# A change to a kernel

A Trainium2 kernel in Tile for eight cores. Each change is traced through the code before it is run; then its result is given, and at the end why.

## The inputs

From the reference program:

~~~python
kernel_name = 'mk_adj_ffn_d1_adj_256_4eeb09'
def setup_float32(seed: int = 0):
    np.random.seed(seed)
    _w = jnp.asarray
    def _rec_inputs():
        import jax
        import jax.numpy as jnp
        _gk = jax.random.key(0)
        x = -0.001003 + 1 * jax.random.normal(jax.random.fold_in(_gk, 1), (3327, 256), jnp.float32)
        _w = (1.0 + jnp.arange(3327, dtype=jnp.float32)) ** -0.5
        _w = _w / _w.mean()
        _pij = jnp.clip(0.00240457 * _w[:, None] * _w[None, :], 0.0, 1.0)
        _a = jax.random.uniform(jax.random.fold_in(_gk, 2), (3327, 3327)) < _pij
        _a = jnp.logical_or(_a, jnp.eye(3327, dtype=bool))
        _af = _a.astype(jnp.float32)
        adj = _af
        return x, adj
    x, adj = _rec_inputs()
    def _L0_gnn_setup():
        import jax, jax.numpy as jnp
        import numpy as np
        N = 6144
        H = 4
        D = 64
        IN_F = 256
        OUT_F = 256
        ALPHA = 0.2
        LN_EPS = 1e-05
        ADJ_P = 0.005
        key = jax.random.key(0)
        k1, k2, k3, k4 = jax.random.split(key, 4)
        x = jax.random.normal(k1, (N, IN_F), dtype=jnp.float32)
        u = jax.random.uniform(k2, (N, N))
        adj = (u < ADJ_P).astype(jnp.float32)
        adj = jnp.maximum(adj, jnp.eye(N, dtype=jnp.float32))
        lim_W = 1.414 * np.sqrt(6.0 / (IN_F + OUT_F))
        W = jax.random.uniform(k3, (IN_F, OUT_F), minval=-lim_W, maxval=lim_W, dtype=jnp.float32)
        lim_a = 1.414 * np.sqrt(6.0 / (2 * D + 1))
        a = jax.random.uniform(k4, (2 * D, 1), minval=-lim_a, maxval=lim_a, dtype=jnp.float32)
        gamma = jnp.ones((OUT_F,), dtype=jnp.float32)
        beta = jnp.zeros((OUT_F,), dtype=jnp.float32)
        return {'x': x, 'adj': adj, 'W': W, 'a': a, 'gamma': gamma, 'beta': beta}
    _L0_gnn_all = _L0_gnn_setup()
    _L0_gnn_in = {k: v for k, v in _L0_gnn_all.items() if k in ('W', 'a', 'gamma', 'beta', )}
    del _L0_gnn_all
    def _L0_ffn_setup():
        import jax, jax.numpy as jnp
        import numpy as np
        D_MODEL = 256
        N_EXPERTS = 16
        HIDDEN = 512
        SCALE = 0.02
        key = jax.random.key(0)
        ks = jax.random.split(key, 5)
        x = jax.random.normal(ks[0], (4, 8192, D_MODEL), dtype=jnp.float32)
        gate_w = jax.random.normal(ks[1], (D_MODEL, N_EXPERTS), dtype=jnp.float32) * SCALE
        gate_b = jnp.zeros((N_EXPERTS,), dtype=jnp.float32)
        w1 = jax.random.normal(ks[2], (N_EXPERTS, D_MODEL, HIDDEN), dtype=jnp.float32) * SCALE
        w2 = jax.random.normal(ks[3], (N_EXPERTS, D_MODEL, HIDDEN), dtype=jnp.float32) * SCALE
        w3 = jax.random.normal(ks[4], (N_EXPERTS, HIDDEN, D_MODEL), dtype=jnp.float32) * SCALE
        return {'x': x, 'gate_w': gate_w, 'gate_b': gate_b, 'w1': w1, 'w2': w2, 'w3': w3}
    _L0_ffn_all = _L0_ffn_setup()
    _L0_ffn_in = {k: v for k, v in _L0_ffn_all.items() if k in ('gate_w', 'gate_b', 'w1', 'w2', 'w3', )}
    del _L0_ffn_all
    return {
        "x": x,
        "adj": adj,
        "L0_gnn_W": _L0_gnn_in["W"],
        "L0_gnn_a": _L0_gnn_in["a"],
        "L0_gnn_gamma": _L0_gnn_in["gamma"],
        "L0_gnn_beta": _L0_gnn_in["beta"],
        "L0_ffn_gate_w": _L0_ffn_in["gate_w"],
        "L0_ffn_gate_b": _L0_ffn_in["gate_b"],
        "L0_ffn_w1": _L0_ffn_in["w1"],
        "L0_ffn_w2": _L0_ffn_in["w2"],
        "L0_ffn_w3": _L0_ffn_in["w3"],
    }
def setup_inputs():
    return {k: jnp.asarray(v).astype(jnp.bfloat16) for k, v in setup_float32(0).items()}
~~~

## The kernel

This version passes the check below.

~~~python
import concourse.bass as bass
import concourse.tile as tile
from concourse import masks, mybir
from concourse.libnrt import PhysicalAddress
from concourse.replica_groups import get_dma_mask_from_physical, logical_to_physical_core_id
BF = mybir.dt.bfloat16
F32 = mybir.dt.float32
I32 = mybir.dt.int32
U32 = mybir.dt.uint32
OP = mybir.AluOpType
AF = mybir.ActivationFunctionType
AX = mybir.AxisListType
N = 3327
D = 256
TOK = 416
CH = 104
NT = 4
NJ = 13
XJ = (4, 4, 4, 1)
EARLY = 6
NE = 16
CAP = 32
HID = 512
EPS = 1e-5
ROOT_ENGINES = 4
def to_root(tc, cc, sem, every, mine):
    for arm in tc.SwitchCoreId([mybir.EngineType.Pool], n=128):
        rank = arm.logical % 8
        if rank == 0:
            cc.wait_entry_barrier(synchronizes=[every[:]])
            cc.wait_inc(sem, 7 * ROOT_ENGINES, acquire=[every[:]])
            continue
        root = logical_to_physical_core_id(arm.logical - rank)
        pa = PhysicalAddress.from_phys(root)
        mask = get_dma_mask_from_physical(arm.pa.phys, root)
        engines = [e for e in range(16) if mask >> e & 1]
        picked = engines[:ROOT_ENGINES]
        cc.remote_dma(
            every[:, rank], mine[:], remote_sem=sem, pid=pa.pnc, routing_id=pa.rid,
            dma_engine_mask=sum(1 << e for e in picked),
        )
def input_shard_spec():
    return {}
def kernel(tc, ins, outs):
    nc = tc.nc
    out = outs[0]
    x, adj = ins["x"], ins["adj"]
    pid = nc.partition_id([mybir.EngineType.SP, mybir.EngineType.Pool])
    row0 = nc.s_assert_within(
        pid * TOK - pid // 7, 0, N - TOK,
        skip_runtime_bounds_check_because="pid is in range(8), so row0 is at most 7 * 416 - 1",
    )
    with tc.sbuf_pool(name="big", bufs=1) as big, tc.sbuf_pool(name="wk", bufs=2) as wk, tc.psum_pool(
        name="ps", bufs=1
    ) as ps:
        def bank(tag, bufs=1, dtype=F32):
            n = 512 if dtype == F32 else 1024
            return ps.tile([128, n], dtype, name="b" + tag, tag=tag, bufs=bufs)
        dum = big.tile([1, 1], F32, name="dum")
        nc.vector.memset(dum[:], 0.0)
        nc.scalar.activation(dum[:], dum[:], AF.Silu)
        A = [big.tile([CH, N + 1], BF, name=f"A{t}") for t in range(NT)]
        X = [big.tile([128, nj, 2, D], BF, name=f"X{i}") for i, nj in enumerate(XJ)]
        xown = big.tile([CH, NT, D], BF, name="xown")
        w1 = [big.tile([128, 2, 2, HID], BF, name=f"w1_{g}") for g in range(8)]
        w2 = [big.tile([128, 2, 2, HID], BF, name=f"w2_{g}") for g in range(8)]
        w3 = [big.tile([128, 2, 4, D], BF, name=f"w3_{g}") for g in range(8)]
        Wg = big.tile([128, 2, D], BF, name="Wg")
        gw = big.tile([128, 2, NE], BF, name="gw")
        gb = big.tile([1, NE], BF, name="gb")
        gam = big.tile([CH, D], BF, name="gam")
        bet = big.tile([CH, D], BF, name="bet")
        nc.vector.memset(X[3][96:128], 0.0)
        for t in range(NT):
            nc.vector.memset(A[t][:, N : N + 1], 0.0)
        def load_adj(t):
            nc.sync.dma_start(out=A[t][:96, :N], in_=adj[bass.ds(row0 + CH * t, 96), :])
            nc.sync.dma_start(out=A[t][96:CH, :N], in_=adj[bass.ds(row0 + CH * t + 96, 8), :])
        for i in range(3):
            nc.sync.dma_start(
                out=X[i][:],
                in_=x[1024 * i : 1024 * (i + 1), :].rearrange("(j p k) d -> p j (k d)", p=128, k=2),
            )
        nc.gpsimd.dma_start(
            out=X[3][:112, 0], in_=x[3072:3296, :].rearrange("(p k) d -> p k d", k=2)
        )
        nc.gpsimd.dma_start(
            out=X[3][112:127, 0], in_=x[3296:3326, :].rearrange("(p k) d -> p k d", k=2)
        )
        nc.gpsimd.dma_start(out=X[3][127:128, 0, 0], in_=x[3326:3327, :])
        nc.gpsimd.dma_start(out=xown[:], in_=x[bass.ds(row0, TOK), :].rearrange("(t p) d -> p t d", p=CH))
        nc.gpsimd.dma_start(out=Wg[:], in_=ins["L0_gnn_W"].rearrange("(c p) d -> p c d", p=128))
        nc.gpsimd.dma_start(out=gw[:], in_=ins["L0_ffn_gate_w"].rearrange("(c p) e -> p c e", p=128))
        nc.gpsimd.dma_start(out=gb[:], in_=ins["L0_ffn_gate_b"][None, :])
        nc.gpsimd.dma_start(out=gam[:], in_=ins["L0_gnn_gamma"][:].partition_broadcast(CH))
        nc.gpsimd.dma_start(out=bet[:], in_=ins["L0_gnn_beta"][:].partition_broadcast(CH))
        for t in range(NT):
            load_adj(t)
        for g in range(8):
            e = slice(2 * g, 2 * g + 2)
            nc.sync.dma_start(out=w1[g][:], in_=ins["L0_ffn_w1"][e].rearrange("e (c p) h -> p e c h", p=128))
            nc.sync.dma_start(out=w2[g][:], in_=ins["L0_ffn_w2"][e].rearrange("e (c p) h -> p e c h", p=128))
            nc.sync.dma_start(out=w3[g][:], in_=ins["L0_ffn_w3"][e].rearrange("e (c p) h -> p e c h", p=128))
        ident = big.tile([128, 128], BF, name="ident")
        masks.make_identity(nc, ident[:])
        ident4 = big.tile([CH, CH], F32, name="ident4")
        nc.vector.tensor_copy(ident4[:], ident[:CH, :CH])
        triu = big.tile([CH, CH], BF, name="triu")
        nc.gpsimd.memset(triu[:], 1.0)
        nc.gpsimd.affine_select(
            out=triu[:], in_=triu[:], compare_op=OP.is_gt, fill=0.0, base=0, pattern=[[1, CH]], channel_multiplier=-1
        )
        cen = big.tile([128, 2, 128], BF, name="cen")
        nc.gpsimd.memset(cen[:], -1.0 / D)
        nc.vector.tensor_add(cen[:, 0, :], cen[:, 0, :], ident[:])
        slot = big.tile([CH, CAP], F32, name="slot")
        nc.gpsimd.iota(
            slot[:], pattern=[[1, CAP]], base=-128, channel_multiplier=0, allow_small_or_imprecise_dtypes=True
        )
        iexp = big.tile([CH, NE], F32, name="iexp")
        nc.gpsimd.iota(
            iexp[:], pattern=[[1, NE]], base=0, channel_multiplier=0, allow_small_or_imprecise_dtypes=True
        )
        ones = big.tile([1, CH], BF, name="ones")
        nc.vector.memset(ones[:], 1.0)
        onec = big.tile([CH, 1], BF, name="onec")
        nc.vector.memset(onec[:], 1.0)
        nhalf = big.tile([128, 2], F32, name="nhalf")
        nc.vector.memset(nhalf[:], -0.5)
        Wc = big.tile([128, 2, D], BF, name="Wc")
        for m in range(2):
            pw = bank("C")
            for k in range(2):
                nc.tensor.matmul(
                    pw[:, :D], lhsT=cen[:, 0 if k == m else 1, :], rhs=Wg[:, k, :], start=k == 0, stop=k == 1
                )
            nc.vector.tensor_copy(Wc[:, m, :], pw[:, :D])
        xpb = big.tile([CH, NT, D], F32, name="xpb")
        xeT = big.tile([128, 2, NE, NT, CAP], BF, name="xeT")
        junk = xeT[:CH].rearrange("p c e t s -> p (c e t s)")[:, : N + 1]
        deg = big.tile([CH, NT], F32, name="deg")
        MT = [big.tile([128, NJ, 2 * CH], F32, name=f"MT{h}") for h in range(2)]
        def mask(t):
            nc.vector.tensor_scalar(A[t][:], A[t][:], 0.0, None, op0=OP.is_gt)
        def degree(t):
            nc.scalar.activation(junk, A[t][:], AF.Copy, accum_out=deg[:, t : t + 1])
        def transposes(h, vec):
            for gi, j0 in enumerate(range(0, NJ, 2)):
                nj = min(2, NJ - j0)
                pt = bank("A", 2)
                pv = pt[:, : 2 * 2 * CH].rearrange("p (j n) -> p j n", j=2)
                for j in range(j0, j0 + nj):
                    for q in range(2):
                        nc.tensor.transpose(
                            pv[:, j - j0, q * CH : (q + 1) * CH],
                            A[2 * h + q][:].bitcast(F32)[:, j * 128 : (j + 1) * 128],
                            ident4[:],
                        )
                if gi in vec:
                    nc.vector.tensor_copy(MT[h][:, j0 : j0 + nj, :], pv[:, :nj, :])
                else:
                    nc.scalar.copy(MT[h][:, j0 : j0 + nj, :], pv[:, :nj, :])
        def rsqrt(y, v, n):
            t = wk.tile([128, n], F32, name="rsq_t")
            nc.vector.tensor_scalar(t[:].bitcast(I32), v.bitcast(I32), 1, None, op0=OP.logical_shift_right)
            nc.vector.tensor_scalar(
                y.bitcast(I32), t[:].bitcast(I32), -1.0, float(0x5F3759DF), op0=OP.mult, op1=OP.add
            )
            for _ in range(3):
                nc.vector.tensor_tensor(t[:], y, y, OP.mult)
                nc.vector.tensor_tensor(t[:], t[:], v, OP.mult)
                nc.vector.tensor_scalar(t[:], t[:], -0.5, 1.5, op0=OP.mult, op1=OP.add)
                nc.vector.tensor_tensor(y, y, t[:], OP.mult)
        def stats(b):
            pieces = (2 * b, 2 * b + 1)
            cols = [(i, j, k) for i in pieces for j in range(XJ[i]) for k in range(2)]
            n = len(cols)
            st = big.tile([128, n, 6], F32, name=f"xst{b}")
            for c, (i, j, k) in enumerate(cols):
                nc.vector.bn_stats(st[:, c, :], X[i][:, j, k, :])
            dm = wk.tile([128, n], F32, name="xdm")
            ve = wk.tile([128, n], F32, name="xve")
            xr = big.tile([128, n], F32, name=f"xr{b}")
            nc.vector.tensor_sub(dm[:], st[:, :, 1], st[:, :, 4])
            nc.vector.scalar_tensor_tensor(dm[:], dm[:], 0.25, dm[:], op0=OP.mult, op1=OP.mult)
            nc.vector.tensor_add(ve[:], st[:, :, 2], st[:, :, 5])
            nc.vector.tensor_scalar(ve[:], ve[:], 1.0 / D, EPS, op0=OP.mult, op1=OP.add)
            nc.vector.tensor_add(ve[:], ve[:], dm[:])
            rsqrt(xr[:], ve[:], n)
            for c, (i, j, k) in enumerate(cols):
                eng = nc.gpsimd if c % 4 == 3 else nc.vector
                eng.tensor_scalar(
                    X[i][:, j, k, :], X[i][:, j, k, :], xr[:, c : c + 1], 1.0, op0=OP.mult, op1=OP.mult
                )
        yTs = big.tile([128, 2, TOK], BF, name="yTs")
        xn = big.tile([CH, NT, D], BF, name="xn")
        x2 = big.tile([CH, NT, D], F32, name="x2")
        posM = big.tile([CH, NT, NE], F32, name="posM")
        Gm = big.tile([CH, NT, NE], F32, name="Gm")
        cnt = big.tile([1, NT, NE], F32, name="cnt")
        def aggregate(h):
            mt = MT[h][:].bitcast(BF).rearrange("p j (n k) -> p j n k", k=2)
            py = [bank(f"D{f}") for f in range(2)]
            for j in range(NJ):
                for k in range(2):
                    for f in range(2):
                        nc.tensor.matmul(
                            py[f][:, : 2 * CH],
                            lhsT=X[j // 4][:, j % 4, k, f * 128 : (f + 1) * 128],
                            rhs=mt[:, j, :, k],
                            start=j == 0 and k == 0,
                            stop=j == NJ - 1 and k == 1,
                        )
            nc.vector.tensor_copy(yTs[:, 0, h * 2 * CH : (h + 1) * 2 * CH], py[0][:, : 2 * CH])
            nc.scalar.copy(yTs[:, 1, h * 2 * CH : (h + 1) * 2 * CH], py[1][:, : 2 * CH])
        def layer(h):
            ts = (2 * h, 2 * h + 1)
            tt = slice(2 * h, 2 * h + 2)
            ph = [bank("D2"), bank("D3")]
            mv = wk.tile([CH, 2, 2], F32, name="mv")
            for q, t in enumerate(ts):
                for f in range(2):
                    nc.tensor.matmul(
                        ph[q][:CH, :D], lhsT=yTs[:, f, t * CH : (t + 1) * CH], rhs=Wc[:, f, :],
                        start=f == 0, stop=f == 1,
                    )
                st = wk.tile([CH, 6], F32, name="st")
                nc.vector.bn_stats(st[:], ph[q][:CH, :D])
                nc.vector.bn_aggr(mv[:, q, :], st[:])
            ve = wk.tile([CH, 2], F32, name="ve")
            rs = wk.tile([CH, 2], F32, name="rs")
            nc.vector.tensor_add(ve[:], mv[:, :, 1], deg2[:, tt])
            nc.gpsimd.tensor_tensor(rs[:], ve[:], nhalf[:CH, :], OP.pow)
            mv2 = wk.tile([CH, 2, 2], F32, name="mv2")
            for q, t in enumerate(ts):
                t1 = wk.tile([CH, D], F32, name="t1")
                nc.vector.scalar_tensor_tensor(
                    t1[:], ph[q][:CH, :D], mv[:, q, 0:1], gam[:], op0=OP.subtract, op1=OP.mult
                )
                nc.vector.scalar_tensor_tensor(
                    x2[:, t, :], t1[:], rs[:, q : q + 1], xpb[:, t, :], op0=OP.mult, op1=OP.add
                )
                st2 = wk.tile([CH, 6], F32, name="st2")
                nc.vector.bn_stats(st2[:], x2[:, t, :])
                nc.vector.bn_aggr(mv2[:, q, :], st2[:])
            ve2 = wk.tile([CH, 2], F32, name="ve2")
            rs2 = wk.tile([CH, 2], F32, name="rs2")
            nc.vector.tensor_scalar(ve2[:], mv2[:, :, 1], EPS, None, op0=OP.add)
            nc.gpsimd.tensor_tensor(rs2[:], ve2[:], nhalf[:CH, :], OP.pow)
            for q, t in enumerate(ts):
                nc.vector.tensor_scalar(
                    xn[:, t, :], x2[:, t, :], mv2[:, q, 0:1], rs2[:, q : q + 1], op0=OP.subtract, op1=OP.mult
                )
            pt = bank("C", 1, BF)
            ptv = pt[:, : 4 * CH].rearrange("p (q c n) -> p q c n", q=2, c=2)
            for q, t in enumerate(ts):
                for c in range(2):
                    nc.tensor.transpose(ptv[:, q, c, :], xn[:, t, c * 128 : (c + 1) * 128], ident[:CH, :CH])
            xnT = wk.tile([128, 2, 2, CH], BF, name="xnT")
            nc.vector.tensor_copy(xnT[:], ptv)
            pl = bank("C")
            plv = pl[:CH, : 2 * NE].rearrange("p (q e) -> p q e", q=2)
            for q in range(2):
                nc.tensor.matmul(plv[:, q, :], lhsT=ones[:], rhs=gb[:], start=True, stop=False)
                for c in range(2):
                    nc.tensor.matmul(plv[:, q, :], lhsT=xnT[:, q, c, :], rhs=gw[:, c, :], start=False, stop=c == 1)
            lg = wk.tile([CH, 2, NE], F32, name="lg")
            nc.vector.tensor_copy(lg[:], plv)
            v8 = wk.tile([CH, 2, 8], F32, name="v8")
            i8 = wk.tile([CH, 2, 8], U32, name="i8")
            for q in range(2):
                nc.vector.max(v8[:, q, :], lg[:, q, :])
            for q in range(2):
                nc.vector.max_index(i8[:, q, :], v8[:, q, :], lg[:, q, :])
            i2 = wk.tile([CH, 2, 2], F32, name="i2")
            nc.vector.tensor_copy(i2[:], i8[:, :, 0:2])
            df = wk.tile([CH, 2], F32, name="df")
            nc.vector.tensor_sub(df[:], v8[:, :, 0], v8[:, :, 1])
            th = wk.tile([CH, 2], F32, name="th")
            nc.scalar.activation(th[:], df[:], AF.Tanh, scale=0.5)
            oh = wk.tile([CH, 2, 2, NE], F32, name="oh")
            nc.vector.tensor_tensor(
                oh[:],
                i2[:, :, :, None].to_broadcast([CH, 2, 2, NE]),
                iexp[:, None, None, :].to_broadcast([CH, 2, 2, NE]),
                OP.is_equal,
            )
            mk = wk.tile([CH, 2, NE], BF, name="mk")
            nc.vector.tensor_add(mk[:], oh[:, :, 0, :], oh[:, :, 1, :])
            pr = bank("C")
            prv = pr[:CH, : 2 * NE].rearrange("p (q e) -> p q e", q=2)
            nc.tensor.matmul(prv, lhsT=triu[:], rhs=mk[:], start=True, stop=True)
            nc.vector.scalar_tensor_tensor(posM[:, tt, :], mk[:], -128.0, prv, op0=OP.mult, op1=OP.add)
            gt = wk.tile([CH, 2, 2], F32, name="gt")
            nc.vector.tensor_scalar(gt[:, :, 0], th[:], 0.5, 0.5, op0=OP.mult, op1=OP.add)
            nc.vector.tensor_scalar(gt[:, :, 1], th[:], -0.5, 0.5, op0=OP.mult, op1=OP.add)
            nc.gpsimd.tensor_tensor(oh[:], oh[:], gt[:, :, :, None].to_broadcast([CH, 2, 2, NE]), OP.mult)
            nc.gpsimd.tensor_tensor(Gm[:, tt, :], oh[:, :, 0, :], oh[:, :, 1, :], OP.add)
            pc = bank("C")
            pcv = pc[:1, : 2 * NE].rearrange("p (q e) -> p q e", q=2)
            nc.tensor.matmul(pcv, lhsT=onec[:], rhs=mk[:], start=True, stop=True)
            nc.vector.tensor_copy(cnt[:, tt, :], pcv)
        def slots(t):
            nc.vector.tensor_tensor(
                P[:, t],
                posM[:, t, :, None].to_broadcast([CH, NE, CAP]),
                slot[:, None, :].to_broadcast([CH, NE, CAP]),
                OP.is_equal,
            )
            nc.gpsimd.tensor_tensor(G[:, t], P[:, t], Gm[:, t, :, None].to_broadcast([CH, NE, CAP]), OP.mult)
        def dispatch(t):
            for c in range(2):
                pd = bank("A", 2)
                nc.tensor.matmul(
                    pd[:], lhsT=xn[:, t, c * 128 : (c + 1) * 128], rhs=P[:, t].rearrange("p e s -> p (e s)"),
                    start=True, stop=True,
                )
                src = pd[:].rearrange("p (e s) -> p e s", e=NE)
                if c == 0:
                    nc.vector.tensor_copy(xeT[:, c, :, t, :], src)
                else:
                    nc.scalar.copy(xeT[:, c, :, t, :], src)
        def gtrans(q):
            pg = bank("C")
            for i in range(4):
                for t in range(NT):
                    nc.tensor.matmul(
                        pg[32 * t : 32 * t + 32, i * CH : (i + 1) * CH],
                        lhsT=G[:, t, 4 * q + i, :],
                        rhs=ident[:CH, :CH],
                        start=True, stop=True, tile_position=(0, 32 * t), skip_group_check=True,
                    )
            nc.scalar.copy(GT[:, 4 * q : 4 * q + 4, :], pg[:, : 4 * CH].rearrange("p (i n) -> p i n", i=4))
        def up(e, part=None, hd=None):
            g, i = e // 2, e % 2
            t0, nt = (0, NT) if part is None else (2 * part, 2)
            n = nt * CAP
            xs = [xeT[:, c, e, t0 : t0 + nt].rearrange("p t s -> p (t s)") for c in range(2)]
            if part is None:
                p1 = bank("A", 2)[:].rearrange("p (m s) -> p m s", m=4)
            else:
                pa = bank("A", 2)[:].rearrange("p (u m s) -> p u m s", u=2, m=4)
                p1 = pa[:, 0]
            for m in range(4):
                for c in range(2):
                    nc.tensor.matmul(
                        p1[:, m, :], lhsT=w1[g][:, i, c, m * 128 : (m + 1) * 128], rhs=xs[c],
                        start=c == 0, stop=c == 1,
                    )
            sl = wk.tile([128, 4, 128], BF, name="sl")
            nc.scalar.activation(sl[:, :, :n], p1, AF.Silu)
            p2 = bank("B")[:].rearrange("p (m s) -> p m s", m=4) if part is None else pa[:, 1]
            for m in range(4):
                for c in range(2):
                    nc.tensor.matmul(
                        p2[:, m, :], lhsT=w2[g][:, i, c, m * 128 : (m + 1) * 128], rhs=xs[c],
                        start=c == 0, stop=c == 1,
                    )
            if hd is None:
                hd = wk.tile([128, 4, 128], BF, name="hd")
            nc.vector.tensor_tensor(hd[:, :, t0 * CAP : t0 * CAP + n], p2, sl[:, :, :n], OP.mult)
            return hd
        def down(e, hd):
            g, i = e // 2, e % 2
            p3 = bank("C")
            for m in range(4):
                nc.tensor.matmul(p3[:, :D], lhsT=hd[:, m, :], rhs=w3[g][:, i, m, :], start=m == 0, stop=m == 3)
            y = wk.tile([128, D], BF, name="y")
            if e % 2 == 0:
                nc.vector.tensor_copy(y[:], p3[:, :D])
            else:
                nc.scalar.copy(y[:], p3[:, :D])
            return y
        def combine(e, y, acc):
            for t in range(NT):
                nc.tensor.matmul(
                    acc[t][:CH, :D],
                    lhsT=GT[32 * t : 32 * t + 32, e, :],
                    rhs=y[32 * t : 32 * t + 32, :],
                    start=e == 0, stop=e == NE - 1, tile_position=(32 * t, 0),
                )
        def experts(early):
            acc = [bank(f"D{t}") for t in range(NT)]
            hds, ys = {}, {}
            for e in range(NE + 2):
                if e < NE:
                    hds[e] = up(e, 1, early[e]) if e in early else up(e)
                if 0 <= e - 1 < NE:
                    ys[e - 1] = down(e - 1, hds.pop(e - 1))
                if 0 <= e - 2 < NE:
                    combine(e - 2, ys.pop(e - 2), acc)
            return acc
        def absorb(acc, t, dst):
            nc.vector.tensor_add(dst, x2[:, t, :], acc[t][:CH, :D])
        for t in range(NT):
            nc.gpsimd.tensor_add(xpb[:, t, :], xown[:, t, :], bet[:])
        stats(0)
        mask(0)
        degree(0)
        mask(1)
        degree(1)
        transposes(0, (0, 3))
        stats(1)
        aggregate(0)
        mask(2)
        mask(3)
        transposes(1, (1, 4))
        aggregate(1)
        degree(2)
        degree(3)
        deg2 = big.tile([CH, NT], F32, name="deg2")
        for h in range(2):
            hs = slice(2 * h, 2 * h + 2)
            nc.vector.scalar_tensor_tensor(deg2[:, hs], deg[:, hs], EPS, deg[:, hs], op0=OP.mult, op1=OP.mult)
        P = big.tile([CH, NT, NE, CAP], BF, name="P", tag="A0")
        G = big.tile([CH, NT, NE, CAP], BF, name="G", tag="A1")
        layer(0)
        for t in (0, 1):
            slots(t)
            dispatch(t)
        layer(1)
        for t in (2, 3):
            slots(t)
            dispatch(t)
        hdE = big.tile([128, EARLY, 4, 128], BF, name="hdE", tag="MT0")
        early = {e: hdE[:, e] for e in range(EARLY)}
        for e in early:
            up(e, 0, early[e])
        GT = big.tile([128, NE, CH], BF, name="GT", tag="X1")
        for q in range(4):
            gtrans(q)
        every = big.tile([CH, 8, NT, D], BF, name="every", tag="MT1")
        nc.gpsimd.memset(every[:].rearrange("p r t d -> p (r t d)").bitcast(F32), 0.0)
        acc = experts(early)
        cmax = big.tile([1, 1], F32, name="cmax")
        nc.vector.reduce_max(cmax[:], cnt[:].rearrange("p t e -> p (t e)"), axis=AX.X)
        cmi = big.tile([1, 1], I32, name="cmi")
        nc.vector.tensor_copy(cmi[:], cmax[:])
        nmax = nc.values_load(cmi[:1, :1], min_val=0, max_val=CH, skip_runtime_bounds_check_because="a count of the tokens of one chunk")
        for t in range(NT):
            absorb(acc, t, x2[:, t, :])
        with tc.If(nmax > CAP):
            with tc.For_i(1, (nmax + (CAP - 1)) // CAP, 1):
                nc.vector.tensor_scalar(slot[:], slot[:], float(CAP), None, op0=OP.add)
                for t in range(NT):
                    slots(t)
                    dispatch(t)
                for q in range(4):
                    gtrans(q)
                acc2 = experts({})
                for t in range(NT):
                    absorb(acc2, t, x2[:, t, :])
        mine = big.tile([CH, NT, D], BF, name="mine", tag="X0")
        nc.vector.tensor_copy(mine[:], x2[:])
        with tc.collective(replica_groups=[list(range(8))], shared_outs=[every[:]], sems=1) as cc:
            (recv,) = cc.sems
            to_root(tc, cc, recv, every, mine)
        nc.scalar.dma_start(out=out[:TOK, :].rearrange("(t p) d -> p t d", p=CH), in_=mine[:])
        for r in range(1, 7):
            nc.sync.dma_start(
                out=out[r * TOK : (r + 1) * TOK, :].rearrange("(t p) d -> p t d", p=CH), in_=every[:, r]
            )
        nc.sync.dma_start(
            out=out[7 * TOK + CH - 1 : N, :].rearrange("(t p) d -> p t d", p=CH), in_=every[:, 7, 1:]
        )
        nc.scalar.dma_start(out=out[7 * TOK : 7 * TOK + CH - 1, :], in_=every[1:, 7, 0])
~~~

## The check

Each version is built for the chip and then run in the instruction-level simulator with its race detector on. The run must end, and the outputs must be finite and agree with the reference within bounds. A version can fail by a data race, a semaphore race, a deadlock, NaN or inf, wrong values, a read of memory that it has not written, or a refusal by the build. The simulator fills memory that was never written with NaN and refuses most reads of bytes that still belong to an earlier tile. Tile gives a tile its slot at its first write; tiles of one tag take their slots in the order in which the code first writes them, while other ready work may be reordered; a deadlock over slots is found when the kernel is built. The race detector takes semaphore waits and drains, with what follows from them, as order. Queue order serves between TensorE's matmuls and transposes, except in the row-tile case below; on another engine it does not order a compute instruction's write after an earlier compute instruction's read, whatever the distance. It also counts as data races, when nothing orders them, two engines on one PSUM bank and 32-partition quadrant, reads included; two matmuls from different row tiles of one tiling mode into one bank and quadrant; and two Pool instructions in which different Q7 cores both read or both write the same 16 partitions, the cores being counted from each operand's start partition. A wait on an engine's compute instruction covers its earlier compute instructions. Most reads of SBUF or PSUM bytes last written under another tensor's name are refused, padding included.

## Change 1, to the kernel above

~~~diff
--- before.py
+++ after.py
@@ -17,28 +17,31 @@
 NT = 4
 NJ = 13
 XJ = (4, 4, 4, 1)
-EARLY = 6
+ACT_COLS = (2, 3, 2, 1)
 NE = 16
 CAP = 32
 HID = 512
 EPS = 1e-5
-ROOT_ENGINES = 4
-def to_root(tc, cc, sem, every, mine):
+def root_mask(base, rank):
+    return get_dma_mask_from_physical(
+        logical_to_physical_core_id(base + rank), logical_to_physical_core_id(base)
+    )
+def to_root(tc, cc, every, mine):
     for arm in tc.SwitchCoreId([mybir.EngineType.Pool], n=128):
         rank = arm.logical % 8
+        base = arm.logical - rank
         if rank == 0:
-            cc.wait_entry_barrier(synchronizes=[every[:]])
-            cc.wait_inc(sem, 7 * ROOT_ENGINES, acquire=[every[:]])
+            cc.wait_entry_barrier(synchronizes=[e[:] for e in every])
+            n = sum(root_mask(base, r).bit_count() for r in range(1, 8))
+            for t in range(NT):
+                cc.wait_inc(cc.sems[t], n, acquire=[every[t][:]])
             continue
-        root = logical_to_physical_core_id(arm.logical - rank)
-        pa = PhysicalAddress.from_phys(root)
-        mask = get_dma_mask_from_physical(arm.pa.phys, root)
-        engines = [e for e in range(16) if mask >> e & 1]
-        picked = engines[:ROOT_ENGINES]
-        cc.remote_dma(
-            every[:, rank], mine[:], remote_sem=sem, pid=pa.pnc, routing_id=pa.rid,
-            dma_engine_mask=sum(1 << e for e in picked),
-        )
+        pa = PhysicalAddress.from_phys(logical_to_physical_core_id(base))
+        for t in range(NT):
+            cc.remote_dma(
+                every[t][:, rank], mine[t][:], remote_sem=cc.sems[t], pid=pa.pnc, routing_id=pa.rid,
+                dma_engine_mask=root_mask(base, rank),
+            )
 def input_shard_spec():
     return {}
 def kernel(tc, ins, outs):
@@ -81,13 +84,13 @@
                 out=X[i][:],
                 in_=x[1024 * i : 1024 * (i + 1), :].rearrange("(j p k) d -> p j (k d)", p=128, k=2),
             )
-        nc.gpsimd.dma_start(
+        nc.scalar.dma_start(
             out=X[3][:112, 0], in_=x[3072:3296, :].rearrange("(p k) d -> p k d", k=2)
         )
-        nc.gpsimd.dma_start(
+        nc.scalar.dma_start(
             out=X[3][112:127, 0], in_=x[3296:3326, :].rearrange("(p k) d -> p k d", k=2)
         )
-        nc.gpsimd.dma_start(out=X[3][127:128, 0, 0], in_=x[3326:3327, :])
+        nc.scalar.dma_start(out=X[3][127:128, 0, 0], in_=x[3326:3327, :])
         nc.gpsimd.dma_start(out=xown[:], in_=x[bass.ds(row0, TOK), :].rearrange("(t p) d -> p t d", p=CH))
         nc.gpsimd.dma_start(out=Wg[:], in_=ins["L0_gnn_W"].rearrange("(c p) d -> p c d", p=128))
         nc.gpsimd.dma_start(out=gw[:], in_=ins["L0_ffn_gate_w"].rearrange("(c p) e -> p c e", p=128))
@@ -100,6 +103,8 @@
             e = slice(2 * g, 2 * g + 2)
             nc.sync.dma_start(out=w1[g][:], in_=ins["L0_ffn_w1"][e].rearrange("e (c p) h -> p e c h", p=128))
             nc.sync.dma_start(out=w2[g][:], in_=ins["L0_ffn_w2"][e].rearrange("e (c p) h -> p e c h", p=128))
+        for g in range(8):
+            e = slice(2 * g, 2 * g + 2)
             nc.sync.dma_start(out=w3[g][:], in_=ins["L0_ffn_w3"][e].rearrange("e (c p) h -> p e c h", p=128))
         ident = big.tile([128, 128], BF, name="ident")
         masks.make_identity(nc, ident[:])
@@ -136,62 +141,80 @@
                 )
             nc.vector.tensor_copy(Wc[:, m, :], pw[:, :D])
         xpb = big.tile([CH, NT, D], F32, name="xpb")
-        xeT = big.tile([128, 2, NE, NT, CAP], BF, name="xeT")
-        junk = xeT[:CH].rearrange("p c e t s -> p (c e t s)")[:, : N + 1]
+        xeT = [big.tile([128, 2, NE, 2, CAP], BF, name=f"xeT{h}") for h in range(2)]
+        HN = (N + 1) // 2
+        junk = xeT[1][:CH].rearrange("p c e t s -> p (c e t s)")[:, :HN]
         deg = big.tile([CH, NT], F32, name="deg")
+        degp = big.tile([CH, NT, 2], F32, name="degp")
         MT = [big.tile([128, NJ, 2 * CH], F32, name=f"MT{h}") for h in range(2)]
         def mask(t):
             nc.vector.tensor_scalar(A[t][:], A[t][:], 0.0, None, op0=OP.is_gt)
         def degree(t):
-            nc.scalar.activation(junk, A[t][:], AF.Copy, accum_out=deg[:, t : t + 1])
-        def transposes(h, vec):
-            for gi, j0 in enumerate(range(0, NJ, 2)):
-                nj = min(2, NJ - j0)
-                pt = bank("A", 2)
-                pv = pt[:, : 2 * 2 * CH].rearrange("p (j n) -> p j n", j=2)
+            for i in range(2):
+                nc.scalar.activation(
+                    junk, A[t][:, i * HN : (i + 1) * HN], AF.Copy, accum_out=degp[:, t, i : i + 1]
+                )
+        def transposes(t, vec):
+            h, q = t // 2, t % 2
+            for gi, j0 in enumerate(range(0, NJ, 4)):
+                nj = min(4, NJ - j0)
+                pt = bank("A", 3)
+                pv = pt[:, : 4 * CH].rearrange("p (j n) -> p j n", j=4)
                 for j in range(j0, j0 + nj):
-                    for q in range(2):
-                        nc.tensor.transpose(
-                            pv[:, j - j0, q * CH : (q + 1) * CH],
-                            A[2 * h + q][:].bitcast(F32)[:, j * 128 : (j + 1) * 128],
-                            ident4[:],
-                        )
+                    nc.tensor.transpose(
+                        pv[:, j - j0, :], A[t][:].bitcast(F32)[:, j * 128 : (j + 1) * 128], ident4[:]
+                    )
+                dst = MT[h][:, j0 : j0 + nj, q * CH : (q + 1) * CH]
                 if gi in vec:
-                    nc.vector.tensor_copy(MT[h][:, j0 : j0 + nj, :], pv[:, :nj, :])
+                    nc.vector.tensor_copy(dst, pv[:, :nj, :])
                 else:
-                    nc.scalar.copy(MT[h][:, j0 : j0 + nj, :], pv[:, :nj, :])
+                    nc.scalar.copy(dst, pv[:, :nj, :])
         def rsqrt(y, v, n):
             t = wk.tile([128, n], F32, name="rsq_t")
             nc.vector.tensor_scalar(t[:].bitcast(I32), v.bitcast(I32), 1, None, op0=OP.logical_shift_right)
             nc.vector.tensor_scalar(
                 y.bitcast(I32), t[:].bitcast(I32), -1.0, float(0x5F3759DF), op0=OP.mult, op1=OP.add
             )
-            for _ in range(3):
-                nc.vector.tensor_tensor(t[:], y, y, OP.mult)
+            for _ in range(2):
+                nc.vector.scalar_tensor_tensor(t[:], y, -0.5, y, op0=OP.mult, op1=OP.mult)
                 nc.vector.tensor_tensor(t[:], t[:], v, OP.mult)
-                nc.vector.tensor_scalar(t[:], t[:], -0.5, 1.5, op0=OP.mult, op1=OP.add)
-                nc.vector.tensor_tensor(y, y, t[:], OP.mult)
+                nc.vector.scalar_tensor_tensor(y, t[:], 1.5, y, op0=OP.add, op1=OP.mult)
         def stats(b):
-            pieces = (2 * b, 2 * b + 1)
-            cols = [(i, j, k) for i in pieces for j in range(XJ[i]) for k in range(2)]
-            n = len(cols)
-            st = big.tile([128, n, 6], F32, name=f"xst{b}")
-            for c, (i, j, k) in enumerate(cols):
+            vcols, acols = [], []
+            for i in (2 * b, 2 * b + 1):
+                cs = [(i, j, k) for j in range(XJ[i]) for k in range(2)]
+                vcols += cs[: len(cs) - ACT_COLS[i]]
+                acols += cs[len(cs) - ACT_COLS[i] :]
+            nv, na = len(vcols), len(acols)
+            n = nv + na
+            st = big.tile([128, nv, 6], F32, name=f"xst{b}")
+            sa = big.tile([128, na], F32, name=f"xsa{b}")
+            sb = big.tile([128, na], F32, name=f"xsb{b}")
+            for c, (i, j, k) in enumerate(vcols):
                 nc.vector.bn_stats(st[:, c, :], X[i][:, j, k, :])
-            dm = wk.tile([128, n], F32, name="xdm")
+            for c, (i, j, k) in enumerate(acols):
+                for func, acc in ((AF.Square, sb), (AF.Identity, sa)):
+                    jk = wk.tile([128, D], BF, name="jk")
+                    nc.scalar.activation(jk[:], X[i][:, j, k, :], func, accum_out=acc[:, c : c + 1])
+            dm = wk.tile([128, nv], F32, name="xdm")
             ve = wk.tile([128, n], F32, name="xve")
             xr = big.tile([128, n], F32, name=f"xr{b}")
             nc.vector.tensor_sub(dm[:], st[:, :, 1], st[:, :, 4])
-            nc.vector.scalar_tensor_tensor(dm[:], dm[:], 0.25, dm[:], op0=OP.mult, op1=OP.mult)
-            nc.vector.tensor_add(ve[:], st[:, :, 2], st[:, :, 5])
+            nc.vector.tensor_add(ve[:, :nv], st[:, :, 2], st[:, :, 5])
+            nc.vector.scalar_tensor_tensor(dm[:], dm[:], D / 4, dm[:], op0=OP.mult, op1=OP.mult)
+            nc.vector.scalar_tensor_tensor(sa[:], sa[:], -1.0 / D, sa[:], op0=OP.mult, op1=OP.mult)
+            nc.vector.tensor_add(ve[:, :nv], ve[:, :nv], dm[:])
+            nc.vector.tensor_add(ve[:, nv:], sa[:], sb[:])
             nc.vector.tensor_scalar(ve[:], ve[:], 1.0 / D, EPS, op0=OP.mult, op1=OP.add)
-            nc.vector.tensor_add(ve[:], ve[:], dm[:])
             rsqrt(xr[:], ve[:], n)
-            for c, (i, j, k) in enumerate(cols):
-                eng = nc.gpsimd if c % 4 == 3 else nc.vector
-                eng.tensor_scalar(
-                    X[i][:, j, k, :], X[i][:, j, k, :], xr[:, c : c + 1], 1.0, op0=OP.mult, op1=OP.mult
-                )
+            for c, (i, j, k) in enumerate(vcols + acols):
+                xc, r = X[i][:, j, k, :], xr[:, c : c + 1]
+                if c % 4 == 3:
+                    nc.gpsimd.tensor_scalar(xc, xc, r, 1.0, op0=OP.mult, op1=OP.mult)
+                elif c % 4 == 1 and c < 12:
+                    nc.scalar.activation(xc, xc, AF.Identity, scale=r)
+                else:
+                    nc.vector.tensor_scalar(xc, xc, r, 1.0, op0=OP.mult, op1=OP.mult)
         yTs = big.tile([128, 2, TOK], BF, name="yTs")
         xn = big.tile([CH, NT, D], BF, name="xn")
         x2 = big.tile([CH, NT, D], F32, name="x2")
@@ -232,13 +255,14 @@
             nc.vector.tensor_add(ve[:], mv[:, :, 1], deg2[:, tt])
             nc.gpsimd.tensor_tensor(rs[:], ve[:], nhalf[:CH, :], OP.pow)
             mv2 = wk.tile([CH, 2, 2], F32, name="mv2")
+            t1 = wk.tile([CH, 2, D], F32, name="t1")
+            for q in range(2):
+                nc.vector.scalar_tensor_tensor(
+                    t1[:, q, :], ph[q][:CH, :D], mv[:, q, 0:1], gam[:], op0=OP.subtract, op1=OP.mult
+                )
             for q, t in enumerate(ts):
-                t1 = wk.tile([CH, D], F32, name="t1")
                 nc.vector.scalar_tensor_tensor(
-                    t1[:], ph[q][:CH, :D], mv[:, q, 0:1], gam[:], op0=OP.subtract, op1=OP.mult
-                )
-                nc.vector.scalar_tensor_tensor(
-                    x2[:, t, :], t1[:], rs[:, q : q + 1], xpb[:, t, :], op0=OP.mult, op1=OP.add
+                    x2[:, t, :], t1[:, q, :], rs[:, q : q + 1], xpb[:, t, :], op0=OP.mult, op1=OP.add
                 )
                 st2 = wk.tile([CH, 6], F32, name="st2")
                 nc.vector.bn_stats(st2[:], x2[:, t, :])
@@ -264,14 +288,12 @@
                 nc.tensor.matmul(plv[:, q, :], lhsT=ones[:], rhs=gb[:], start=True, stop=False)
                 for c in range(2):
                     nc.tensor.matmul(plv[:, q, :], lhsT=xnT[:, q, c, :], rhs=gw[:, c, :], start=False, stop=c == 1)
-            lg = wk.tile([CH, 2, NE], F32, name="lg")
-            nc.vector.tensor_copy(lg[:], plv)
             v8 = wk.tile([CH, 2, 8], F32, name="v8")
             i8 = wk.tile([CH, 2, 8], U32, name="i8")
             for q in range(2):
-                nc.vector.max(v8[:, q, :], lg[:, q, :])
+                nc.vector.max(v8[:, q, :], plv[:, q, :])
             for q in range(2):
-                nc.vector.max_index(i8[:, q, :], v8[:, q, :], lg[:, q, :])
+                nc.vector.max_index(i8[:, q, :], v8[:, q, :], plv[:, q, :])
             i2 = wk.tile([CH, 2, 2], F32, name="i2")
             nc.vector.tensor_copy(i2[:], i8[:, :, 0:2])
             df = wk.tile([CH, 2], F32, name="df")
@@ -292,14 +314,14 @@
             nc.tensor.matmul(prv, lhsT=triu[:], rhs=mk[:], start=True, stop=True)
             nc.vector.scalar_tensor_tensor(posM[:, tt, :], mk[:], -128.0, prv, op0=OP.mult, op1=OP.add)
             gt = wk.tile([CH, 2, 2], F32, name="gt")
-            nc.vector.tensor_scalar(gt[:, :, 0], th[:], 0.5, 0.5, op0=OP.mult, op1=OP.add)
-            nc.vector.tensor_scalar(gt[:, :, 1], th[:], -0.5, 0.5, op0=OP.mult, op1=OP.add)
+            nc.gpsimd.tensor_scalar(gt[:, :, 0], th[:], 0.5, 0.5, op0=OP.mult, op1=OP.add)
+            nc.gpsimd.tensor_scalar(gt[:, :, 1], th[:], -0.5, 0.5, op0=OP.mult, op1=OP.add)
             nc.gpsimd.tensor_tensor(oh[:], oh[:], gt[:, :, :, None].to_broadcast([CH, 2, 2, NE]), OP.mult)
             nc.gpsimd.tensor_tensor(Gm[:, tt, :], oh[:, :, 0, :], oh[:, :, 1, :], OP.add)
             pc = bank("C")
             pcv = pc[:1, : 2 * NE].rearrange("p (q e) -> p q e", q=2)
             nc.tensor.matmul(pcv, lhsT=onec[:], rhs=mk[:], start=True, stop=True)
-            nc.vector.tensor_copy(cnt[:, tt, :], pcv)
+            nc.scalar.copy(cnt[:, tt, :], pcv)
         def slots(t):
             nc.vector.tensor_tensor(
                 P[:, t],
@@ -310,16 +332,16 @@
             nc.gpsimd.tensor_tensor(G[:, t], P[:, t], Gm[:, t, :, None].to_broadcast([CH, NE, CAP]), OP.mult)
         def dispatch(t):
             for c in range(2):
-                pd = bank("A", 2)
+                pd = bank("A", 3)
                 nc.tensor.matmul(
                     pd[:], lhsT=xn[:, t, c * 128 : (c + 1) * 128], rhs=P[:, t].rearrange("p e s -> p (e s)"),
                     start=True, stop=True,
                 )
                 src = pd[:].rearrange("p (e s) -> p e s", e=NE)
                 if c == 0:
-                    nc.vector.tensor_copy(xeT[:, c, :, t, :], src)
+                    nc.vector.tensor_copy(xeT[t // 2][:, c, :, t % 2, :], src)
                 else:
-                    nc.scalar.copy(xeT[:, c, :, t, :], src)
+                    nc.scalar.copy(xeT[t // 2][:, c, :, t % 2, :], src)
         def gtrans(q):
             pg = bank("C")
             for i in range(4):
@@ -331,40 +353,29 @@
                         start=True, stop=True, tile_position=(0, 32 * t), skip_group_check=True,
                     )
             nc.scalar.copy(GT[:, 4 * q : 4 * q + 4, :], pg[:, : 4 * CH].rearrange("p (i n) -> p i n", i=4))
-        def up(e, part=None, hd=None):
+        def up(e, h):
             g, i = e // 2, e % 2
-            t0, nt = (0, NT) if part is None else (2 * part, 2)
-            n = nt * CAP
-            xs = [xeT[:, c, e, t0 : t0 + nt].rearrange("p t s -> p (t s)") for c in range(2)]
-            if part is None:
-                p1 = bank("A", 2)[:].rearrange("p (m s) -> p m s", m=4)
-            else:
-                pa = bank("A", 2)[:].rearrange("p (u m s) -> p u m s", u=2, m=4)
-                p1 = pa[:, 0]
+            xs = [xeT[h][:, c, e].rearrange("p t s -> p (t s)") for c in range(2)]
+            pu = bank("A", 3)[:].rearrange("p (u m s) -> p u m s", u=2, m=4)
+            for u, w in enumerate((w1, w2)):
+                for m in range(4):
+                    for c in range(2):
+                        nc.tensor.matmul(
+                            pu[:, u, m, :], lhsT=w[g][:, i, c, m * 128 : (m + 1) * 128], rhs=xs[c],
+                            start=c == 0, stop=c == 1,
+                        )
+            sl = wk.tile([128, 4, 2 * CAP], BF, name="sl")
+            nc.scalar.activation(sl[:], pu[:, 0], AF.Silu)
+            nc.vector.tensor_tensor(
+                hd[e // 8][:, e % 8, :, h * 2 * CAP : (h + 1) * 2 * CAP], pu[:, 1], sl[:], OP.mult
+            )
+        def down(e):
+            g, i = e // 2, e % 2
+            p3 = bank("C") if e % 2 else bank("A", 3)
             for m in range(4):
-                for c in range(2):
-                    nc.tensor.matmul(
-                        p1[:, m, :], lhsT=w1[g][:, i, c, m * 128 : (m + 1) * 128], rhs=xs[c],
-                        start=c == 0, stop=c == 1,
-                    )
-            sl = wk.tile([128, 4, 128], BF, name="sl")
-            nc.scalar.activation(sl[:, :, :n], p1, AF.Silu)
-            p2 = bank("B")[:].rearrange("p (m s) -> p m s", m=4) if part is None else pa[:, 1]
-            for m in range(4):
-                for c in range(2):
-                    nc.tensor.matmul(
-                        p2[:, m, :], lhsT=w2[g][:, i, c, m * 128 : (m + 1) * 128], rhs=xs[c],
-                        start=c == 0, stop=c == 1,
-                    )
-            if hd is None:
-                hd = wk.tile([128, 4, 128], BF, name="hd")
-            nc.vector.tensor_tensor(hd[:, :, t0 * CAP : t0 * CAP + n], p2, sl[:, :, :n], OP.mult)
-            return hd
-        def down(e, hd):
-            g, i = e // 2, e % 2
-            p3 = bank("C")
-            for m in range(4):
-                nc.tensor.matmul(p3[:, :D], lhsT=hd[:, m, :], rhs=w3[g][:, i, m, :], start=m == 0, stop=m == 3)
+                nc.tensor.matmul(
+                    p3[:, :D], lhsT=hd[e // 8][:, e % 8, m, :], rhs=w3[g][:, i, m, :], start=m == 0, stop=m == 3
+                )
             y = wk.tile([128, D], BF, name="y")
             if e % 2 == 0:
                 nc.vector.tensor_copy(y[:], p3[:, :D])
@@ -379,14 +390,15 @@
                     rhs=y[32 * t : 32 * t + 32, :],
                     start=e == 0, stop=e == NE - 1, tile_position=(32 * t, 0),
                 )
-        def experts(early):
+        def experts(halves):
             acc = [bank(f"D{t}") for t in range(NT)]
-            hds, ys = {}, {}
+            ys = {}
             for e in range(NE + 2):
                 if e < NE:
-                    hds[e] = up(e, 1, early[e]) if e in early else up(e)
+                    for h in halves:
+                        up(e, h)
                 if 0 <= e - 1 < NE:
-                    ys[e - 1] = down(e - 1, hds.pop(e - 1))
+                    ys[e - 1] = down(e - 1)
                 if 0 <= e - 2 < NE:
                     combine(e - 2, ys.pop(e - 2), acc)
             return acc
@@ -395,23 +407,23 @@
         for t in range(NT):
             nc.gpsimd.tensor_add(xpb[:, t, :], xown[:, t, :], bet[:])
         stats(0)
-        mask(0)
-        degree(0)
-        mask(1)
-        degree(1)
-        transposes(0, (0, 3))
         stats(1)
+        for t in (0, 1):
+            mask(t)
+            transposes(t, (0,))
         aggregate(0)
-        mask(2)
-        mask(3)
-        transposes(1, (1, 4))
+        for t in (2, 3):
+            mask(t)
+            transposes(t, (0, 2))
         aggregate(1)
-        degree(2)
-        degree(3)
+        for t in range(NT):
+            degree(t)
         deg2 = big.tile([CH, NT], F32, name="deg2")
         for h in range(2):
             hs = slice(2 * h, 2 * h + 2)
-            nc.vector.scalar_tensor_tensor(deg2[:, hs], deg[:, hs], EPS, deg[:, hs], op0=OP.mult, op1=OP.mult)
+            nc.gpsimd.tensor_tensor(deg[:, hs], degp[:, hs, 0], degp[:, hs, 1], OP.add)
+            nc.gpsimd.tensor_tensor(deg2[:, hs], deg[:, hs], deg[:, hs], OP.mult)
+            nc.gpsimd.tensor_scalar(deg2[:, hs], deg2[:, hs], EPS, None, op0=OP.mult)
         P = big.tile([CH, NT, NE, CAP], BF, name="P", tag="A0")
         G = big.tile([CH, NT, NE, CAP], BF, name="G", tag="A1")
         layer(0)
@@ -422,21 +434,26 @@
         for t in (2, 3):
             slots(t)
             dispatch(t)
-        hdE = big.tile([128, EARLY, 4, 128], BF, name="hdE", tag="MT0")
-        early = {e: hdE[:, e] for e in range(EARLY)}
-        for e in early:
-            up(e, 0, early[e])
+        hd = [big.tile([128, 8, 4, 4 * CAP], BF, name=f"hd{i}", tag=f"MT{i}") for i in range(2)]
+        for e in range(NE):
+            up(e, 0)
         GT = big.tile([128, NE, CH], BF, name="GT", tag="X1")
         for q in range(4):
             gtrans(q)
-        every = big.tile([CH, 8, NT, D], BF, name="every", tag="MT1")
-        nc.gpsimd.memset(every[:].rearrange("p r t d -> p (r t d)").bitcast(F32), 0.0)
-        acc = experts(early)
+        every = [
+            big.tile([CH, 8, D], BF, name=f"every{t}", tag=tag) for t, tag in enumerate(("A2", "A3", "X2", "X0"))
+        ]
+        for t in range(NT):
+            nc.gpsimd.memset(every[t][:].rearrange("p r d -> p (r d)").bitcast(F32), 0.0)
+        acc = experts((1,))
         cmax = big.tile([1, 1], F32, name="cmax")
         nc.vector.reduce_max(cmax[:], cnt[:].rearrange("p t e -> p (t e)"), axis=AX.X)
         cmi = big.tile([1, 1], I32, name="cmi")
         nc.vector.tensor_copy(cmi[:], cmax[:])
         nmax = nc.values_load(cmi[:1, :1], min_val=0, max_val=CH, skip_runtime_bounds_check_because="a count of the tokens of one chunk")
+        mine = [big.tile([CH, D], BF, name=f"mine{t}") for t in range(NT)]
+        for t in range(NT):
+            absorb(acc, t, mine[t][:])
         for t in range(NT):
             absorb(acc, t, x2[:, t, :])
         with tc.If(nmax > CAP):
@@ -447,20 +464,19 @@
                     dispatch(t)
                 for q in range(4):
                     gtrans(q)
-                acc2 = experts({})
+                acc2 = experts((0, 1))
                 for t in range(NT):
                     absorb(acc2, t, x2[:, t, :])
-        mine = big.tile([CH, NT, D], BF, name="mine", tag="X0")
-        nc.vector.tensor_copy(mine[:], x2[:])
-        with tc.collective(replica_groups=[list(range(8))], shared_outs=[every[:]], sems=1) as cc:
-            (recv,) = cc.sems
-            to_root(tc, cc, recv, every, mine)
-        nc.scalar.dma_start(out=out[:TOK, :].rearrange("(t p) d -> p t d", p=CH), in_=mine[:])
-        for r in range(1, 7):
+            for t in range(NT):
+                nc.vector.tensor_copy(mine[t][:], x2[:, t, :])
+        with tc.collective(replica_groups=[list(range(8))], shared_outs=[e[:] for e in every], sems=NT) as cc:
+            to_root(tc, cc, every, mine)
+        for t in range(NT):
+            nc.scalar.dma_start(out=out[t * CH : (t + 1) * CH, :], in_=mine[t][:])
+        for t in range(NT):
             nc.sync.dma_start(
-                out=out[r * TOK : (r + 1) * TOK, :].rearrange("(t p) d -> p t d", p=CH), in_=every[:, r]
-            )
-        nc.sync.dma_start(
-            out=out[7 * TOK + CH - 1 : N, :].rearrange("(t p) d -> p t d", p=CH), in_=every[:, 7, 1:]
-        )
-        nc.scalar.dma_start(out=out[7 * TOK : 7 * TOK + CH - 1, :], in_=every[1:, 7, 0])
+                out=out[TOK : 7 * TOK, :].rearrange("(r t p) d -> t p r d", r=6, t=NT)[t], in_=every[t][:, 1:7, :]
+            )
+            p0 = 1 if t == 0 else 0
+            r0 = 7 * TOK + t * CH - 1
+            nc.scalar.dma_start(out=out[r0 + p0 : r0 + CH, :], in_=every[t][p0:, 7, :])
~~~

### Trace

1. The diff in order.
- `to_root`: four semaphores, four `every[t]`/`mine[t]` pairs, the full engine mask instead of its first four engines.
- X[3] loads move to the Activation queue; w3 loads come after all of w1 and w2.
- `xeT` is split in halves; `junk` is a slice of `xeT[1]`; `degree` goes into `degp`.
- `transposes` works per chunk, tag A with 3 slots.
- `rsqrt` has two trips; `stats` is shared with ScalarE.
- `layer`: `t1` is [CH,2,D], `lg` is gone, `gt` is on Pool, `cnt` on ScalarE.
- `up`/`down`/`experts` go by halves with `hd` in tags MT0 and MT1; tag B is gone.
- `every` sits in tags A2, A3, X2, X0; `mine` has its own tiles; output DMAs are recut.

2. PSUM banks. A 3, C 1, D0 to D3 4: eight, as before with A 2, B 1. Every `bank("A", 3)` call agrees. A transpose tile uses 4·104 = 416 of 512 columns; `pu` uses 2·4·64 = 512. Both fit one bank.

3. Do the engines collide in the `pu` bank? All 16 matmuls are traced first, then Silu reads `pu[:, 0]`, then VectorE reads `pu[:, 1]` and needs `sl`. By the Trainium skill on PSUM, two engines on one bank and quadrant collide even at disjoint columns. Here the data order is PE, then ACT, then DVE, through `sl`, and the next user of the slot waits for the release. The matmul groups run c = 0, 1 and close before the next starts, so no bit clearing hurts an open group. No collision.

4. Stats, b=0: X0 gives 6+2 and X1 gives 5+3, so nv=11, na=5, n=16. b=1: X2 6+2, X3 1+1, so nv=7, na=3, n=10. Vector variance: (M2a + M2b + 64·dm²)/256 + EPS, equal to the old formula. ScalarE variance: (sum of squares − sum²/256)/256 + EPS. Both accumulators are fp32 and fully written before `sa` is squared in place. `ve[:, :nv]` and `ve[:, nv:]` cover the whole tile. The order `vcols + acols` matches the columns of `xr`.

5. Is two-trip Newton enough? The step is t = −0.5·y·y·v, y = (t+1.5)·y, the same iteration. A start error near 3.4 % becomes about 0.17 %, then under 1e-5; bf16 X hides that. The zero half-row of X[3] partition 127 (k=1) has variance EPS and yields 0 times a finite number. That half is filled by `memset(X[3][96:128])`, and the moved DMAs still follow it. Values hold.

6. `jk` is written and never read; 10 trips, then 6, over two slots. Each slot is released by its writer, so no slot cycle forms. In-place scaling for c = 1, 5, 9 on ScalarE uses a [128,1] fp32 scale, which ACTIVATE takes.

7. Degree: HN = 1664; `xeT[1]` holds 2·16·2·32 = 2048 elements per partition, so `junk` fits. `A[t]` columns 0..1663 and 1664..3327 include the zeroed column 3327. Pool adds the two partials, squares, and times EPS gives deg²·EPS as before. `dispatch(2)` and `dispatch(3)` overwrite all 128 partitions of `xeT[1]` for t%2 = 0 and 1, c = 0 and 1, before `up(e, 1)`. No junk byte is consumed.

8. Transposes, t=1: groups j0 = 0, 4, 8 with nj=4, then j0=12 with nj=1; destination columns 104..207 of MT[0]. With t=0, both halves are filled before `aggregate(0)`. A bitcast to fp32 has 1664 = 13·128 columns, so the last block ends on the edge.

9. Layer. `max` and `max_index` read `plv` in bank C. The Trainium skill on PSUM allows VectorE reads there, and exempts the match-load and find-index pair from the one-tensor limit; `v8` is in SBUF anyway. The next `bank("C")` waits for both. `gt` on Pool reads `th` from SBUF; `cnt` on ScalarE reads PSUM. Pool touches no PSUM, and its operands all start at partition 0, so the cores line up.

10. Half layout. `hd` column h·64 + tl·32 + s equals t·32 + s for t = 2h + tl; `combine` reads `y[32*t : 32*t + 32]`. `up(e, 0)` runs for e = 0..15 before `experts((1,))`. At loop trip 1, `down(0)` reads `hd[0][:, 0]`, both halves written. At trip 16, `down(15)` reads `hd[1][:, 7]`, written in trip 15. `y` has two slots: trip e produces y[e−1] and frees y[e−2]. Overflow trips use `experts((0, 1))`, writing both halves anew.

11. Slots. `hd` needs 8192 bytes in 10816; P and G 4096 in 6656; `every[t]` 4096 in 6656 or 4096; GT 3328 in 4096. The former holders finish: MT at `aggregate(1)`, A2 and A3 at `degree`, X0 and X2 at `aggregate(1)`, all traced earlier and not depending on the new tiles. No cycle.

12. Space. Growth: `mine` 2048, `t1` 2048, `jk` 1024 and small tiles; gone: wk `hd` 2048, `sl` 1024, `lg`, and 5568 of tag MT1, whose largest tile was the old `every`. Large tiles plus wk come to about 200,000 bytes against about 212,800. Room remains.

13. `mine[t]` is absorbed from x2 before x2 is absorbed in place; both add the same acc. Inside the `If`, `mine` is rewritten from the final x2. Without overflow the first write stands. Either branch leaves it written.

14. Collective. Every sender posts four DMAs, each to its own semaphore; the root waits on `cc.sems[t]` for the sum of mask bits over ranks 1..7. In the old code the count was engines per mask times 7, so one increment per engine. Sender and root compute the mask from the same two cores. Does a 104-row copy over the full mask still post one per engine? Four divides 104; sixteen would not. The width of the mask and the split are not printed, and the Trainium skill does not say for this call. Nothing shown makes it fail. The collective's `shared_outs` lists all four `every` tiles, so memsets precede arrivals.

15. Output rows. Rank 0: t·104. Ranks 1..6: rows 416..2911, view [t] is [104, 6, 256], matching `every[t][:, 1:7, :]`. Rank 7: r0 = 2911, 3015, 3119, 3223; t=0 drops one row, so 2912..3014; t=3 ends at 3327 = N. Complete and disjoint.

16. Weighing. No certain fault was met. The riskiest new access is the remote write into `every[t]` over the whole mask; it is closed by `n = sum(root_mask(base, r).bit_count() for r in range(1, 8))` with one semaphore per t, with the engine split as residual doubt. Forecast: it passes.

Verdict before the run: it passes the check (chance of passing: 76 in 100).

### Result

The version passed the check.

## Why change 1 passed

A near version deadlocked:

~~~text
concourse.bass_interp.DeadlockException: Deadlock detected!
Tile bD0_1831 (needed by I-1694, BassTileLoopBlock from kernel.py::460) is waiting for a slot of tag 'D0' of pool 'ps' (bufs=1); all of that tag's slots are held by bD0_1170.
If the tiles on a line above must be live at the same time, raise bufs= for their tag or give some of them another tag.
Core 0, ins I-2655, InstTensorCopy from kernel.py::471 deadlocked waiting for instruction I-2651, InstTensorTensor from kernel.py::406 to complete in instruction I-2655
Core 0, ins I-2656, InstTensorCopy from kernel.py::471 deadlocked waiting for instruction I-2652, InstTensorTensor from kernel.py::406 to complete in instruction I-2656
[cut]
~~~

From that version to this one:

~~~diff
--- before.py
+++ after.py
@@ -455,7 +455,7 @@
         for t in range(NT):
             absorb(acc, t, mine[t][:])
+        for t in range(NT):
+            absorb(acc, t, x2[:, t, :])
         with tc.If(nmax > CAP):
-            for t in range(NT):
-                absorb(acc, t, x2[:, t, :])
             with tc.For_i(1, (nmax + (CAP - 1)) // CAP, 1):
                 nc.vector.tensor_scalar(slot[:], slot[:], float(CAP), None, op0=OP.add)
~~~

The easiest place to break is the accumulators `acc` on tags D0 to D3, each with one slot. They are read twice after `experts((1,))`: by `absorb(acc, t, mine[t][:])` and by `absorb(acc, t, x2[:, t, :])`. The overflow loop then runs `acc2 = experts((0, 1))`, whose `bank(f"D{t}")` needs the same slots. In the passing version both absorb loops stand before `with tc.If(nmax > CAP):`, so the last reader of `acc` precedes the block and the slots are free when the loop needs them.

The near version differs only in that the second absorb loop sits inside the `If`, before `For_i`. Its message says `bD0_1831`, needed by the `BassTileLoopBlock`, waits for tag `D0`, whose only slot is held by `bD0_1170`. That holder is `acc[0]`: the waiting tile is the loop's `acc2[0]`, and the D0 tile written just before it in the code is `acc[0]`, which is still to be read by the absorb inside the `If`. A language rule says that an `If` schedules everything inside as a discrete unit. The deciding rule, from the message and that one: a tile filled before the block and still read inside it did not give up its single slot to a loop nested in the same block. How the builder orders the release there is not printed. The failure comes while building, so no program reaches a chip.

`mine` then holds on both paths: written before the `If`, rewritten inside it by `tensor_copy(mine[t][:], x2[:, t, :])`.

The trace in hindsight. The forecast was right, but the deciding place was barely tested. Step 13 checks only values of `mine` and x2; the D slots across the `If` are never traced. Step 11's "No cycle." covers the MT, A and X tags and omits `acc`/`acc2`. Step 11 also says the former holders were "traced earlier", which is true. Step 6's "10 trips, then 6" is right: na is 5 and 3, with two functions each. Step 16 names the remote write as riskiest; the near version shows the riskier place was the accumulator release. Step 14 rested on an unprinted engine split; the pass settles its count in the simulator only. Step 12's total of about 200,000 bytes was not added up; the successful build settles space.

To carry over. When a change moves the last read of a one-slot PSUM tile into or out of a conditional block that holds a loop reusing that tag, check that the old tile is released before the block begins.
